# A change to a kernel

A Trainium2 kernel in raw Bass. Each change is traced through the code before it is run; then its result is given, and at the end why.

## The inputs

The reference program's inputs, by name, type and shape:

~~~text
L0_attn_x: float32 [16, 512, 128]
L0_attn_Wq: float32 [128, 128]
L0_attn_bq: float32 [128]
L0_attn_Wk: float32 [128, 128]
L0_attn_bk: float32 [128]
L0_attn_Wv: float32 [128, 128]
L0_attn_bv: float32 [128]
L0_attn_Wo: float32 [128, 128]
L0_attn_bo: float32 [128]
L0_ffn_gate_w: float32 [8, 128]
L0_ffn_w1: float32 [8, 512, 128]
L0_ffn_w2: float32 [8, 128, 512]
L0_ffn_w3: float32 [8, 512, 128]
~~~

## The kernel

This version passes the check below. Parts that the changes do not touch are left out, as marked.

~~~python
from contextlib import ExitStack
import numpy as np
import concourse.bass as bass
from concourse import mybir
P = 128
NB, L, D = 16, 512, 128
NH = 16
DK = D // NH
NT = NB * L
QC = L // P
HG = 4
NG = NH // HG
VW = 32
PARTS = 3
KR = PARTS * PARTS * DK
MR = 2
E, F = 8, 512
FC = F // P
HALVES = 2
TK = HALVES * P
REGION = NT + TK
FULL = 2 * NT // TK - (E - 1)
TILES = FULL + (2 * NT - FULL * TK) // P + E - 1
ROUTED = NB - 3
FIRST = 2 * ROUTED * L // TK - (E - 1)
ROW = 132
# ... lines 27 to 32 left out
def layer(nc, xT, x, wqT, wkT, wvT, woT, bq, bk, bv, bo, gateT, w1T, w3T, w2T, out):
# ... lines 34 to 37 left out
    rows_d = nc.dram_tensor("rows_d", [E * REGION + E * TK, ROW], f32).ap()
# ... lines 39 to 42 left out
    with ctx:
        def sb(name, shape, dt=f32):
            return ctx.enter_context(nc.sbuf_tensor(name + "_sb", shape, dt))
        def sem(name):
            return ctx.enter_context(nc.semaphore(name))
        regions = [sb(f"region{n}", [P, E * F]) for n in range(4)]
        QS = [regions[n][:, :].bitcast(bf16).rearrange("p (h q) -> p h q", h=NH) for n in (0, 1)]
        KS = [regions[n][:, :].bitcast(bf16).rearrange("p (h q) -> p h q", h=NH) for n in (2, 3)]
# ... lines 51 to 69 left out
        VE = [sb(f"values{n}", [P, QC, NH, VW]) for n in range(2)]
# ... lines 71 to 75 left out
        TN = sb("TN", [P, NG, L // VW, VW])
        recips = sb("recips", [P, 2, NG * QC * HG])
        T1, T2 = (sb(n, [P, NG, L // VW, DK]) for n in ("T1", "T2"))
        attn = sb("attn", [P, L // VW, NG, DK])
# ... lines 80 to 89 left out
        mags = sb("magnitudes", [P, QC, E])
        rank = sb("rank", [P, QC])
        H = sb("H", [P, 2, QC, E])
        Hs = sb("Hs", [P, QC, E])
        place = sb("place", [P, QC, E])
        dist = sb("dist", [P, 2, QC, E])
        absl = sb("absl", [P, QC, E])
        factor = sb("factor", [P, 2, QC, E])
        kept = sb("kept", [P, 2, QC, E])
        expd = sb("expd", [P, 2, QC, E])
        wsum = sb("wsum", [P, 2, QC])
        prefix = sb("prefix", [P, 2, QC, E])
        offs = sb("offs", [P, QC + 1, E])
        pos = [sb(f"pos{n}", [P, 2, QC], i32) for n in range(2)]
# ... lines 104 to 109 stand in the diff
        f_stats = sb("final_stats", [P, 2, QC, 6])
        partition = sb("partition", [P, 1])
        tab = sb("tab", [1, 5, TILES])
        tabc = sb("tabc", [1, 7, E])
        padded = sb("padded", [1, 2, 2 * E])
        tabi, end_i = sb("tabi", [1, E], i32), sb("end_i", [1, E], i32)
        row0_i = sb("row0_i", [1, TILES], i32)
        woff_i = sb("woff_i", [1, TILES], i32)
        def psum(name, banks):
            return ctx.enter_context(nc.psum_tensor(name, [P, banks, L], f32))
        mx_ps = [psum(f"mx_ps{n}", 2) for n in range(2)]
        ring_ps = [psum(f"ring_ps{n}", 1) for n in range(3)]
        acc_ps = psum("acc_ps", 1)
        def carve(n, at, words):
            return pt_flat[n][:, at:at + words]
        RING, YRING = 6, 3
        values_flat = VE[0][:, :, :, :].rearrange("p c h v -> p (c h v)")
        XG = [values_flat[:, n * HALVES * ROW:(n + 1) * HALVES * ROW].rearrange("p (w r) -> p w r", w=HALVES)
# ... lines 128 to 133 stand in the diff
        HH = [carve(0, at + n * FC * TK, FC * TK).rearrange("p (c q) -> p c q", c=FC) for n in range(2)]
        at += 2 * FC * TK
        YO = [carve(0, at + n * TK, TK).rearrange("p (w d) -> p w d", w=HALVES) for n in range(YRING)]
        W1T, W3T = ([t[:, :] for t in ts] for ts in (xT_sb, full))
        up_ps, lin_ps = (mx_ps[n][:, :, :].rearrange("p k (c q) -> p (k c) q", q=TK) for n in range(2))
        xgt_ps, y_ps = ring_ps[0][:, 0, :], ring_ps[1][:, 0, :]
        def tile_by_expert(first, last):
            words = (last - first) * E
            return [parts_flat[0][0:1, n * words:(n + 1) * words].rearrange("p (t e) -> p t e", e=E) for n in range(2)]
        FRING, RRING = 6, 4
        def carve3(n):
            return carve(1, n * L, L).rearrange("p (c d) -> p c d", c=QC)
        Y0, Y1 = ([carve3(FRING * k + n) for n in range(FRING)] for k in range(2))
        RES = [carve3(2 * FRING + n) for n in range(RRING)]
        sum_ps = [mx_ps[n // 2][:, n % 2, :] for n in range(4)]
        s_weights_qk, s_weights_qk_last = sem("weights_qk"), 16 * 2
        s_biases_qk = sem("biases_qk")
        s_weights, s_weights_last = sem("weights"), 16 * 8
        s_const, s_woh = sem("constants"), sem("halved_wo")
        s_pre, s_logits, s_mags = sem("gate_sum_step"), sem("logits_done"), sem("magnitudes_done")
        s_ones, s_const_dve = sem("rows_of_ones"), sem("constants_dve")
        s_pool_const, s_warm = sem("pool_constant"), sem("functions_loaded")
        s_xT, s_x = [sem(f"xT_loaded{n}") for n in range(2)], sem("x_loaded")
        s_split, s_split_step = sem("qk_split"), sem("qk_split_step")
        s_k0_split, s_k0_step = sem("first_k_split"), sem("first_k_split_step")
        s_parts_stored = [sem(f"{n}_parts_stored") for n in "qk"]
        s_qk_loaded, UNIT_LOADS = [sem(f"qk_loaded{n}") for n in range(2 * NG)], 16 * 2 * PARTS
        s_v_step = sem("values_without_key0")
        s_mx_ready, s_mx_done = sem("mx_ready"), sem("mx_done")
        s_m_split, s_m_split_step = sem("m_split"), sem("m_split_step")
        s_m_loaded = [sem(f"m_loaded{n}") for n in range(2)]
        s_ring_ready, s_ring_done = sem("ring_ready"), sem("ring_done")
        s_pv_ready, s_acc_drained = sem("pv_ready"), sem("acc_drained")
        s_norm, s_at = sem("norm_step"), sem("attn_transposed")
        s_xb, s_ysum = sem("x_plus_bo"), sem("residual_sum")
        s_ln, s_rstd = sem("ln_step"), sem("rstd_done")
        s_rt, s_expd, s_offs = sem("route_step"), sem("expd_done"), sem("offsets_step")
        s_sent_step, s_scattered = sem("sent_x"), sem("scattered")
        s_tab, s_tab_done = sem("table_step"), sem("table_done")
# ... lines 173 to 179 stand in the diff
        s_y_out = [sem(f"y_scattered{n}") for n in range(YRING)]
        s_f_in = [sem(f"final_loaded{n}") for n in range(FRING)]
        s_f_step, s_f_rstd, s_f_sum = sem("final_step"), sem("final_rstd"), sem("final_sum")
        s_f_norm = sem("final_norm")
        s_f_stored = [sem(f"final_stored{n}") for n in range(RRING)]
        s_f_vareps = sem("final_vareps")
        UNITS, STEPS = NB * NG, 2 * QC
        PERIODS = range(-3 * NG, NB * NG)
        def is_unit(u):
            return 0 <= u < UNITS
        def is_seq(b):
            return 0 <= b < NB
        BEHIND = {(0, 5): ("px", -2), (1, 3): ("v0", 1), (1, 5): ("v1", 1), (2, 3): ("wo0", -1), (2, 5): ("wo1", -1),
                  (3, 1): ("q", 3), (3, 5): ("k", 3)}
# ... lines 194 to 213 left out
        TAIL_RING = {(1, 1): ("px", NB - 2), (4, 0): ("wo0", NB - 1), (4, 1): ("wo1", NB - 1),
                     (15, 1): ("px", NB - 1)}
        TAIL = ring_count
        for what in TAIL_RING.values():
            ring_at[what] = ring_count
            ring_count += 1
        def bank_of(n):
            return ring_ps[n % 3 if n < TAIL else 2][:, 0, :]
        def qk_loaded(u):
            return s_qk_loaded[u % (2 * NG)], UNIT_LOADS * (u // (2 * NG) + 1)
        def split_no(b, which):
            return 2 * b + which - (b > 0)
        def split_done(b, which):
            return (s_k0_split, 1) if (b, which) == (0, 1) else (s_split, split_no(b, which) + 1)
        def halves(t):
# ... lines 229 to 234 stand in the diff
            return 0 <= t < TILES
        SPARE, SENT = 16, 16 * 2 * QC
        NORM, LN, RT, SENT_STEPS, OFFS = 6, 2 * QC, 20, QC + 3, QC + 1
        block = ctx.enter_context(nc.Block())
        @block.sync
        def _(sp):
            def load_xT(b):
                if is_seq(b - 2):
                    sp.wait_ge(s_ring_ready, ring_at["v1", b - 2] + 1)
                sp.dma_start(xT_sb[b % 2][:, :], xT[:, b * L:(b + 1) * L]).then_inc(s_xT[b % 2], 16)
            load_xT(0)
            for dst, src in ((wq_sb, wqT), (wk_sb, wkT)):
                sp.dma_start(dst[:, :], src).then_inc(s_weights_qk, 16)
            for dst, src in ((wvg_sb[:, 0:D], wvT), (gate_sb[:, :], gateT)):
                sp.dma_start(dst, src).then_inc(s_weights, 16)
            for j in range(HG):
                sp.dma_start(wo_sb[VW * j:VW * (j + 1), :],
# ... lines 252 to 258 left out
            def store_parts(b, which):
# ... lines 260 to 263 left out
                sp.dma_start(parts_d[b % 2, which].rearrange("t d (h q) -> (d h) t q", q=L),
                             qk_parts[which][:, :, :]).then_inc(s_parts_stored[which], 16)
            def load_qk(u):
                b, g = divmod(u, NG)
                if g == 0:
                    sp.wait_ge(s_parts_stored[0], 16 * (b + 1))
                    sp.wait_ge(s_parts_stored[1], 16 * (b + 1))
# ... lines 271 to 277 left out
                for a in range(PARTS):
# ... lines 279 to 282 left out
                    sp.dma_start(KS[b % 2][rows, HG * g:HG * (g + 1), :],
# ... lines 284 to 296 left out
            for p in PERIODS:
# ... lines 298 to 304 left out
                if g == 2:
                    if is_seq(b + 2):
                        store_parts(b + 2, 1)
                    if 2 < b + 3 < NB:
                        load_xT(b + 3)
                if (b, g) in ((-2, 2), (-1, 0)):
                    load_xT(b + 3)
                if is_unit(p + 6):
                    load_qk(p + 6)
                if UNITS - 2 * NG < p <= UNITS - NG:
                    load_weights(p - 1, s_w13, (W1, w1T), (W3, w3T))
                elif p > UNITS - NG:
                    load_weights(p - 1, s_w2, (W2, w2T))
            def pad_end(e):
                sp.wait_ge(s_ends, 1)
                end = sp.value_load(end_i[0:1, e:e + 1], min_val=0, max_val=E * REGION - TK)
                sp.dma_start(rows_d[bass.ds(end, P), :], padrow[:, :]).then_inc(s_pad, 16)
            load_x(NB - 1)
# ... lines 323 to 330 stand in the diff
                elif t == FIRST:
# ... lines 332 to 342 stand in the diff
            def final_load(b):
                if b >= FRING:
                    sp.wait_ge(s_f_sum, b - FRING + 1)
                for s, rows in enumerate((Y0, Y1)):
                    sp.dma_start(rows[b % FRING], y_f[s, b]).then_inc(s_f_in[b % FRING], 16)
            def final_store(b):
                sp.wait_ge(s_f_norm, b + 1)
                sp.dma_start(out_f[b], RES[b % RRING]).then_inc(s_f_stored[b % RRING], 16)
            for b in range(FRING):
                final_load(b)
            for b in range(NB + 3):
                if b + FRING < NB:
                    final_load(b + FRING)
                if b >= 3:
                    final_store(b - 3)
            for b in range(NB - RRING, NB):
                sp.wait_ge(s_f_stored[b % RRING], 16 * (b // RRING + 1))
        @block.tensor
        def _(pe):
# ... lines 362 to 366 left out
            def maxima(u, k):
# ... lines 368 to 374 left out
                for i in range(2):
                    c = 2 * (k % 2) + i
                    last = nc.tensor.matmul(mx_ps[n % 2][:, i, :], QS[b % 2][0:KR, h, P * c:P * (c + 1)],
                                            KS[b % 2][0:KR, h, :], start=True, stop=True)
                last.then_inc(s_mx_ready, 1)
            def scores(u, i):
# ... lines 381 to 385 left out
                nc.tensor.matmul(bank, KS[b % 2][0:KR + MR, h, P * c:P * (c + 1)],
                                 QS[b % 2][0:KR + MR, h, :], start=True, stop=True).then_inc(s_ring_ready, 1)
            def values(u, c):
                b, g = divmod(u, NG)
                if c == 0:
                    if u > 0:
                        pe.wait_ge(s_acc_drained, u)
                    pe.wait_ge(s_ring_done, ring_at["st", u, 15] + 1)
                    pe.wait_ge(s_v_step, 3 * (b + 1))
                for j in range(HG):
                    last = nc.tensor.matmul(acc_ps[VW * j:VW * (j + 1), 0, :], VE[b % 2][:, c, HG * g + j, :],
                                            PT[u % 2][:, j, c, :], start=(c == 0), stop=(c == QC - 1))
                if c == QC - 1:
                    last.then_inc(s_pv_ready, 1)
# ... lines 400 to 404 left out
            def behind(name, b):
                bank = ring_bank(name, b)
                if name == "q":
                    pe.wait_ge(s_xT[b % 2], 16 * (b // 2 + 1))
                    last = nc.tensor.matmul(bank, wq_sb[:, :], xT_sb[b % 2][:, :], start=True, stop=True)
                elif name == "k":
                    last = nc.tensor.matmul(bank, wk_sb[:, :], xT_sb[b % 2][:, :], start=True, stop=True)
                elif name == "gc":
# ... lines 413 to 417 left out
                    last = nc.tensor.transpose(bank[:, 2 * P:3 * P], bo_sb[:, :], ident[:, :])
                elif name == "gw":
                    pe.wait_ge(s_ring_done, ring_at["gc", b] + 1)
                    for n in range(2):
                        last = nc.tensor.matmul(bank[:, E * n:E * (n + 1)], ysum[:, n, :], wvg_sb[:, D:D + E],
                                                start=True, stop=True)
                elif name in ("v0", "v1"):
                    for i in range(QC // 2):
                        c = QC // 2 * int(name[1:]) + i
                        last = nc.tensor.matmul(bank[:, (D + E) * i:(D + E) * (i + 1)], xT_sb[b % 2][:, P * c:P * (c + 1)],
                                                wvg_sb[:, :], start=True, stop=True)
                elif name in ("wo0", "wo1"):
# ... lines 430 to 432 left out
                    for i in range(QC // 2):
                        c = QC // 2 * int(name[2:]) + i
                        last = nc.tensor.matmul(bank[:, (D + E) * i:(D + E) * (i + 1)], attnT[:, P * c:P * (c + 1)],
                                                wog_sb[:, :], start=True, stop=True)
                elif name == "px":
                    pe.wait_ge(s_rt, RT * b + 12)
                    nc.tensor.matmul(bank[:, 0:QC * E], upper[:, :], Hs[:, :, :], start=True, stop=True)
                    last = nc.tensor.matmul(bank[:, QC * E:2 * QC * E], ones[:, :], Hs[:, :, :],
                                            start=True, stop=True)
                last.then_inc(s_ring_ready, 1)
            pe.wait_ge(s_weights_qk, s_weights_qk_last)
            for p in PERIODS:
                b, g = divmod(p, NG)
                for k in range(STEPS):
# ... lines 447 to 449 left out
                        maxima(p + 2, k)
                    if p + 2 in (0, 1):
                        for n in range(2):
                            nc.tensor.matmul(acc_ps[:, 0, :], QS[0][0:KR, HG * (p + 2), 0:P],
                                             KS[0][0:KR, HG * (p + 2), :], start=True, stop=True)
                    if is_unit(p):
                        scores(p, 2 * k + 1)
                    if is_unit(p - 1) and k % 2 == 1:
                        values(p - 1, k // 2)
                    if k == 1 and is_unit(p + 1):
                        negmax_to_rows(p + 1)
                    if (p, k) in ONCE:
                        behind(*ONCE[p, k])
                    if (g, k) in BEHIND:
# ... lines 464 to 477 stand in the diff
                for c in range(FC):
                    n = P * halves(t)
                    last = nc.tensor.matmul(up_ps[:, c, 0:n], W1T[t % 2][:, P * c:P * (c + 1)], XGT[t % 2][:, 0:n],
                                            start=True, stop=True)
                last.then_inc(s_up, 1)
            def tile_lin(t):
                pe.wait_ge(s_w_copied, 2 * t + 2)
                if t >= 1:
                    pe.wait_ge(s_h, t)
                for c in range(FC):
                    n = P * halves(t)
                    last = nc.tensor.matmul(lin_ps[:, c, 0:n], W3T[t % 2][:, P * c:P * (c + 1)], XGT[t % 2][:, 0:n],
                                            start=True, stop=True)
                last.then_inc(s_lin, 1)
            def tile_down(t):
                if t == FIRST:
                    pe.wait_ge(s_tab_done, 3)
                expert = pe.value_load(woff_i[0:1, t:t + 1], min_val=0, max_val=(E - 1) * F)
                if t == 0:
                    pe.wait_ge(s_w2, 16 * NG)
                pe.wait_ge(s_h, t + 1)
                if t >= 2:
                    pe.wait_ge(s_y, t - 1)
                for w in range(halves(t)):
                    at = TK * (t % 2) + D * w
                    for c in range(FC):
                        last = nc.tensor.matmul(y_ps[:, at:at + D], HH[t % 2][:, c, P * w:P * (w + 1)],
                                                W2[:, bass.ds(expert + c * D, D)], start=(c == 0), stop=(c == FC - 1))
                last.then_inc(s_y_ready, 1)
            def beside(t, place):
                if t == 0:
                    for c in (0, 1) if place == 0 else (2, 3):
                        values(UNITS - 1, c)
                if (t, place) in TAIL_RING:
                    behind(*TAIL_RING[t, place])
# ... lines 513 to 529 stand in the diff
            for b in range(NB):
                pe.wait_ge(s_f_in[b % FRING], 16 * 2 * (b // FRING + 1))
                if b >= 4:
                    pe.wait_ge(s_f_norm, b - 3)
                for n, part in enumerate((Y0, Y1)):
                    last = nc.tensor.matmul(sum_ps[b % 4], ident[:, :], part[b % FRING].rearrange("p c d -> p (c d)"),
                                            start=(n == 0), stop=(n == 1))
                last.then_inc(s_f_sum, 1)
        @block.scalar
        def _(act):
            for dst, src in ((bq_sb, bq), (bk_sb, bk)):
                nc.scalar.dma_start(dst[:, :], src).then_inc(s_biases_qk, 16)
            act.wait_ge(s_pool_const, 1)
            nc.scalar.activation(warm[:, :], ones[:, 0:1], ACT.Identity).then_inc(s_warm, 1)
            act.wait_ge(s_biases_qk, 16 * 2)
            def ring_bank(*what):
                act.wait_ge(s_ring_ready, ring_at[what] + 1)
# ... lines 547 to 596 left out
            def load_first_queries(u):
                act.wait_ge(s_parts_stored[0], 16)
# ... lines 599 to 628 left out
                            behind(name, b + off)
                            if (name, b + off) == ("v1", 0):
                                for u in (2, 3):
                                    load_first_queries(u)
                    if (g, k) == (3, 6) and is_seq(b - 1):
                        magnitudes(b - 1)
                    if (g, k) == (0, 4) and is_seq(b - 2):
                        routing_exp(b - 2)
            def copy_weights(t):
                if t >= 2:
                    act.wait_ge(s_lin, t - 1)
                if t == FIRST:
                    act.wait_ge(s_tab_done, 3)
                expert = act.value_load(woff_i[0:1, t:t + 1], min_val=0, max_val=(E - 1) * F)
# ... lines 643 to 650 stand in the diff
            act.wait_ge(s_tab_done, 1)
# ... lines 652 to 659 stand in the diff
                act.wait_ge(s_up, t + 1)
                if t == 0:
# ... lines 662 to 669 stand in the diff
                    routing_exp(NB - 2 if t == 1 else NB - 1)
                for place in range(2):
                    if (t, place) in TAIL_RING:
                        behind(*TAIL_RING[t, place])
            for b in range(NB):
                act.wait_ge(s_f_rstd, 3 * (b + 1))
                if b >= RRING:
                    act.wait_ge(s_f_stored[b % RRING], 16 * (b // RRING))
                for c in range(QC):
                    last = nc.scalar.activation(RES[b % RRING][:, c, :], sum_ps[b % 4][:, P * c:P * (c + 1)], ACT.Identity,
                                                scale=f_rstd[:, b % 2, c:c + 1], bias=f_shift[:, b % 2, c:c + 1])
                last.then_inc(s_f_norm, 1)
        @block.vector
        def _(dve):
# ... lines 684 to 691 left out
            def clear(n):
# ... lines 693 to 695 left out
                cst(V.tensor_scalar(VE[n][:, 0, :, 2 * DK + 1], VE[n][:, 0, :, 2 * DK + 1], notkey0[:, 0:1],
                                    None, ALU.mult))
# ... lines 698 to 718 left out
            def sums_by_query(u):
# ... lines 720 to 723 left out
                V.transpose(TN[:, g, :, :].rearrange("p c v -> p (c v)"), acc_ps[:, 0, :]).then_inc(s_acc_drained, 1)
# ... lines 725 to 727 left out
            def reciprocals(b):
                dve.wait_ge(s_acc_drained, NG * (b + 1))
                V.scalar_tensor_tensor(out=r2, in0=z, scalar=1e-9, in1=z2, op0=ALU.mult, op1=ALU.max)\
# ... lines 731 to 755 left out
            def route(rb, part):
# ... lines 757 to 759 left out
                def best(s, step):
                    V.tensor_reduce(top[:, s, :], LL[:, s, :, :], axis=AXX, op=ALU.max).then_inc(s_rt, 1)
                    rt(step + 1)
                    V.scalar_tensor_tensor(out=dist[:, s, :, :], in0=LL[:, s, :, :], scalar=-1.0,
                                           in1=per_chunk(top[:, s, :]), op0=ALU.mult, op1=ALU.add).then_inc(s_rt, 1)
                def first_of_best(s, step):
                    rt(step)
                    V.scalar_tensor_tensor(out=absl[:, :, :], in0=dist[:, s, :, :], scalar=0.0, in1=rev[:, :, :],
                                           op0=ALU.is_equal, op1=ALU.mult).then_inc(s_rt, 1)
# ... lines 769 to 774 left out
                elif part == 1:
# ... lines 776 to 778 left out
                    V.scalar_tensor_tensor(out=L2, in0=H1, scalar=-BIG, in1=L1,
                                           op0=ALU.mult, op1=ALU.add).then_inc(s_rt, 1)
                    rt(6)
                    best(1, 6)
                elif part == 2:
# ... lines 784 to 787 left out
                    V.tensor_tensor(Hs[:, :, :], H1, H2, ALU.add).then_inc(s_rt, 1)
                elif part == 3:
# ... lines 790 to 793 left out
                    V.scalar_tensor_tensor(out=kept[:, :, :, :], in0=factor[:, :, :, :], scalar=JITTER2,
                                           in1=dist[:, :, :, :], op0=ALU.mult, op1=ALU.is_ge).then_inc(s_rt, 1)
                elif part == 4:
                    rt(14)
                    dve.wait_ge(s_expd, rb + 1)
                    V.tensor_tensor(factor[:, :, :, :], kept[:, :, :, :], expd[:, :, :, :], ALU.mult)\
                     .then_inc(s_rt, 1)
                    rt(15)
                    V.tensor_reduce(wsum[:, :, :], factor[:, :, :, :], axis=AXX, op=ALU.add).then_inc(s_rt, 1)
# ... lines 803 to 807 left out
                else:
                    dve.wait_ge(s_offs, OFFS * (rb + 1))
                    V.tensor_tensor(place[:, :, :], prefix[:, 0, :, :], offs[:, 0:QC, :], ALU.add).then_inc(s_rt, 1)
                    rt(18)
                    V.tensor_tensor(factor[:, :, :, :], H[:, :, :, :], per_choice(place[:, :, :]), ALU.mult)\
# ... lines 813 to 826 left out
            def running_sum():
                of, into = padded[:, 0, :], padded[:, 1, :]
                tb(V.tensor_copy(of[:, E:2 * E], tiles))
                for shift in (1, 2):
                    tb(V.tensor_tensor(into[:, E:2 * E], of[:, E:2 * E], of[:, E - shift:2 * E - shift], ALU.add))
                    of, into = into, of
                tb(V.tensor_tensor(cum, of[:, E:2 * E], of[:, E - 4:2 * E - 4], ALU.add))
            def tile_places(first, last):
                ge, gn = tile_by_expert(first, last)
                which = slice(first, last)
                no = tab[:, 4, 0:last - first]
                def by_tile(x):
                    return x.unsqueeze(1).to_broadcast([1, last - first, E])
                tb(V.tensor_scalar(move, tiles, -1.0, None, ALU.mult))
                tb(V.tensor_tensor(move, move, start, ALU.subtract))
                tb(V.tensor_tensor(move[:, 0:E - 1], move[:, 0:E - 1], start[:, 1:E], ALU.add))
                tb(V.tensor_tensor(ge, tile_no[:, 0:last - first].unsqueeze(2).to_broadcast([1, last - first, E]),
                                   by_tile(cum), ALU.is_ge))
                tb(V.tensor_reduce(expert[:, which], ge, axis=AXX, op=ALU.add))
                tb(V.tensor_tensor(gn, ge, by_tile(move), ALU.mult))
                tb(V.tensor_reduce(no, gn, axis=AXX, op=ALU.add))
            def tile_rows(first, last, rows):
                which = slice(first, last)
                no = tab[:, 4, 0:last - first]
                tb(V.tensor_tensor(no, tile_no[:, 0:last - first], no, ALU.add))
                tb(V.tensor_tensor(no, no, start[:, 0:1].to_broadcast([1, last - first]), ALU.add))
                tb(V.tensor_scalar(row0[:, which], expert[:, which], float(REGION), None, ALU.mult))
                tb(V.scalar_tensor_tensor(out=row0[:, which], in0=no, scalar=float(rows), in1=row0[:, which],
                                          op0=ALU.mult, op1=ALU.add))
                tb(V.tensor_copy(row0_i[:, which], row0[:, which]))
                tb(V.tensor_scalar(woff[:, which], expert[:, which], float(E - 1), float(F), ALU.min, ALU.mult))
                V.tensor_copy(woff_i[:, which], woff[:, which]).then_inc(s_tab_done, 1)
            def take(n):
# ... lines 860 to 862 left out
                tb(V.tensor_tensor(taken, taken, upto, ALU.add))
            def first_tables():
                dve.wait_ge(s_parts_stored[0], 16 * NB)
# ... lines 866 to 870 left out
                whole_tiles(cnt, TK)
                running_sum()
                tile_places(0, FIRST)
                tile_rows(0, FIRST, TK)
                take(FIRST)
            def full_by_expert():
                tb(V.tensor_tensor(cnt, offs[0:1, QC, :], eoff[0:1, :], ALU.subtract))
                whole_tiles(cnt, TK)
# ... lines 879 to 881 left out
            def rest_by_expert():
                tb(V.tensor_scalar_add(cnt, cnt, float(P - 1)))
                whole_tiles(cnt, P)
                tb(V.tensor_scalar(start, taken, float(HALVES), None, ALU.mult))
                tb(V.tensor_tensor(tiles, tiles, start, ALU.subtract))
                running_sum()
            for p in PERIODS:
                b, g = divmod(p, NG)
                for k in range(STEPS):
# ... lines 891 to 906 left out
                    if (p, k) == (UNITS - 2, 2):
                        first_tables()
            def tail(t):
                if t == 0:
                    sums_by_query(UNITS - 2)
                    route(NB - 2, 0)
                    route(NB - 2, 1)
                elif t == 1:
                    sums_by_query(UNITS - 1)
                    reciprocals(NB - 1)
                    route(NB - 2, 2)
                    route(NB - 2, 3)
                elif t == 2:
                    route(NB - 2, 4)
                elif t == 3:
                    attn_to_rows(NB - 1)
                elif t == 4:
                    route(NB - 2, 5)
                elif t == 6:
                    ln_stats(NB - 1)
                    ln_moments(NB - 1)
                elif t in (12, 13):
                    route(NB - 1, 2 * (t - 12))
                    route(NB - 1, 2 * (t - 12) + 1)
                elif t == 15:
                    route(NB - 1, 4)
                elif t == 19:
                    route(NB - 1, 5)
                elif t == 20:
                    V.tensor_copy(end_i[:, :], offs[0:1, QC, :]).then_inc(s_ends, 1)
                elif t == 22:
                    full_by_expert()
                elif t == 24:
                    tile_places(FIRST, FULL)
                elif t == 26:
                    tile_rows(FIRST, FULL, TK)
                elif t == 28:
                    take(FULL - FIRST)
                elif t == 30:
                    rest_by_expert()
                elif t == 32:
# ... lines 948 to 956 stand in the diff
                    for w in range(halves(t - 1)):
                        at = TK * ((t - 1) % 2) + D * w
                        row = XG[(t - 1) % RING][:, w, :]
                        last = V.scalar_tensor_tensor(out=YO[(t - 1) % YRING][:, w, :], in0=y_ps[:, at:at + D],
# ... lines 961 to 972 stand in the diff
                    dve.wait_ge(s_f_step, 2 * QC * (b - 1))
                for c in range(QC):
                    V.bn_stats(f_stats[:, b % 2, c, :], sum_ps[b % 4][:, P * c:P * (c + 1)]).then_inc(s_f_step, 1)
                if b >= 2:
                    dve.wait_ge(s_f_rstd, 3 * (b - 1))
                for c in range(QC):
                    dve.wait_ge(s_f_step, 2 * QC * b + c + 1)
                    V.bn_aggr(f_meanvar[:, b % 2, c, :], f_stats[:, b % 2, c, :]).then_inc(s_f_step, 1)
                dve.wait_ge(s_f_step, 2 * QC * (b + 1))
                V.tensor_scalar(f_vareps[:, b % 2, :], f_meanvar[:, b % 2, :, 1], EPS, None, ALU.add)\
                 .then_inc(s_f_vareps, 1)
        @block.gpsimd
        def _(pool):
            G = nc.gpsimd
# ... lines 987 to 996 left out
            cst(G.tensor_scalar(centre[:, :], ident[:, :], -1.0 / D, 2.0, ALU.add, ALU.mult))
# ... lines 998 to 1000 left out
            cst(G.iota(eoff[:, :], pattern=[[REGION // 64, E]], base=0, channel_multiplier=0,
                       allow_small_or_imprecise_dtypes=True))
            cst(G.tensor_scalar(eoff[:, :], eoff[:, :], 64.0, None, ALU.mult))
# ... lines 1004 to 1008 left out
            cst(G.iota(tab[:, 0, :], pattern=[[1, TILES]], base=0, channel_multiplier=0,
# ... lines 1010 to 1021 left out
            def split_qk(b, which):
# ... lines 1023 to 1025 left out
                if b > 0:
                    pool.wait_ge(s_parts_stored[which], 16 * b)
# ... lines 1028 to 1034 left out
            def values_without_key0(b):
# ... lines 1036 to 1039 left out
                G.tensor_tensor(VEb[:, :, :, 0:DK], VEb[:, :, :, DK:2 * DK],
                                bv_sb[:, :].rearrange("p (h d) -> p h d", h=NH).unsqueeze(1)
                                           .to_broadcast([P, QC, NH, DK]), ALU.add).then_inc(s_v_step, 1)
                pool.wait_ge(s_v_step, 3 * b + 1)
                G.tensor_scalar(VEb[:, 0, :, DK:2 * DK], VEb[:, 0, :, 0:DK], notkey0[:, 0:1], None,
                                ALU.mult).then_inc(s_v_step, 1)
                G.tensor_copy(VEb[:, 1:QC, :, DK:2 * DK], VEb[:, 1:QC, :, 0:DK]).then_inc(s_v_step, 1)
            def normalise(b):
# ... lines 1048 to 1050 left out
                def per_head(n):
                    return recips[:, n, :].unsqueeze(2).to_broadcast([P, NG * L // VW, DK])
                pool.wait_ge(s_norm, NORM * b + 3)
                G.tensor_tensor(by_head(T1), SUMS[:, :, 0:DK], per_head(0), ALU.mult).then_inc(s_norm, 1)
                G.tensor_tensor(by_head(T2), SUMS[:, :, DK:2 * DK], per_head(1), ALU.mult).then_inc(s_norm, 1)
# ... lines 1056 to 1058 left out
                G.tensor_tensor(attn[:, :, :, :].rearrange("p c g d -> p g c d"), T1[:, :, :, :], T2[:, :, :, :],
                                ALU.add).then_inc(s_norm, 1)
            def add_bo(b):
# ... lines 1062 to 1064 left out
                G.tensor_tensor(x_sb[:, :, :], x_sb[:, :, :],
                                bo_sb[:, :].unsqueeze(1).to_broadcast([P, QC, D]), ALU.add).then_inc(s_xb, 1)
            def residual(b):
# ... lines 1068 to 1070 left out
                G.tensor_tensor(pregate[:, :, :], attn_out[:, :, D:D + E], xgate[b % 3][:, :, :], ALU.add)\
# ... lines 1072 to 1075 left out
                G.tensor_tensor(ysum[:, :, :], attn_out[:, :, 0:D], x_sb[:, :, :], ALU.add).then_inc(s_ysum, 1)
            def inverse_deviation(b):
                pool.wait_ge(s_ln, LN * (b + 1))
                G.tensor_scalar(rstd[:, :], meanvar[:, :, 1], EPS, 4.0, ALU.add, ALU.mult).then_inc(s_rstd, 1)
                pool.wait_ge(s_rstd, 2 * b + 1)
                pool.wait_ge(s_pre, 2 * b + 1)
                G.tensor_tensor(pregate[:, :, :], pregate[:, :, :],
                                bog_sb[:, :].unsqueeze(1).to_broadcast([P, QC, E]), ALU.add).then_inc(s_pre, 1)
# ... lines 1084 to 1089 left out
                G.tensor_tensor(LL[:, 0, :, :], pregate[:, :, :],
                                rstd[:, :].unsqueeze(2).to_broadcast([P, QC, E]), ALU.mult).then_inc(s_logits, 1)
            def send_x(b):
# ... lines 1093 to 1096 left out
                for c in range(QC):
                    G.tensor_scalar(first[:, c, :], ysum[:, c, :], meanvar[:, c, 0:1], rstd[:, c:c + 1],
                                    ALU.subtract, ALU.mult).then_inc(s_sent_step, 1)
# ... lines 1100 to 1104 left out
                G.tensor_scalar(dest[:, :, :], dest[:, :, :], float(L), None, ALU.add).then_inc(s_sent_step, 1)
            def count_rows(b):
# ... lines 1107 to 1114 left out
                for c in range(QC):
                    pool.wait_ge(s_offs, OFFS * b + 1 + c)
                    G.tensor_tensor(offs[:, c + 1, :], offs[:, c, :], prefix[:, 1, c, :], ALU.add).then_inc(s_offs, 1)
            def scatter(b, s, chunks=range(QC)):
                pool.wait_ge(s_rt, RT * (b + 1))
                pool.wait_ge(s_sent_step, SENT_STEPS * (b + 1))
                for c in chunks:
                    G.indirect_dma_start(rows_d, bass.IndirectOffsetOnAxis(ap=pos[b % 2][:, s, c:c + 1], axis=0),
                                         XE[b % 2][:, c, s, :], None).then_inc(s_scattered, 16)
            r = E * REGION
            G.dma_start(rows_d[r:r + E * TK, :].rearrange("(e p) w -> p e w", p=P),
                        padrow[:, :].unsqueeze(1).to_broadcast([P, E * HALVES, ROW])).then_inc(s_scattered, 16)
            for p in PERIODS:
# ... lines 1128 to 1155 left out
                if g == 3:
                    if is_seq(b - 1):
                        send_x(b - 1)
                    if b == NB - 1:
# ... lines 1160 to 1163 left out
            def tail(t):
                b = NB - 1
                if t == 0:
                    add_bo(b)
                elif t == 1:
                    normalise(b)
                elif t == 2:
                    count_rows(b - 1)
                elif t == 5:
                    residual(b)
                elif t == 7:
                    inverse_deviation(b)
                elif t == 17:
                    send_x(b)
                elif t == 18:
                    count_rows(b)
                elif 20 <= t < 20 + 2 * QC:
                    scatter(b, *chunk(t - 20))
                if 6 <= t < 6 + 2 * QC:
                    scatter(b - 1, *chunk(t - 6))
            for t in range(TILES):
                tail(t)
                pool.wait_ge(s_y, t + 1)
                for w in range(halves(t)):
                    G.indirect_dma_start(y_d, bass.IndirectOffsetOnAxis(
                        ap=XG[t % RING][:, w, D:D + 1].bitcast(i32), axis=0), YO[t % YRING][:, w, :], None,
                        bounds_check=2 * NT - 1, oob_is_err=False).then_inc(s_y_out[t % YRING], 16)
            for b in range(NB):
# ... lines 1192 to 1195 left out
                G.tensor_scalar(f_negmean[:, n, :], f_meanvar[:, n, :, 0], -1.0, None, ALU.mult).then_inc(s_f_rstd, 1)
# ... lines 1197 to 1199 left out
                G.tensor_tensor(f_shift[:, n, :], f_negmean[:, n, :], f_rstd[:, n, :], ALU.mult).then_inc(s_f_rstd, 1)
# ... lines 1201 to 1205 left out
def kernel(**inputs):
# ... lines 1207 to 1229 left out
    return r.results[0]["out"].reshape(NB, L, D)
~~~

## The check

Each version is built for the chip and then run in the instruction-level simulator with its race detector on. The run must end, and the outputs must be finite and agree with the reference within bounds. A version can fail by a data race, a semaphore race, a deadlock, NaN or inf, wrong values, a read of memory that it has not written, or a refusal by the build. The simulator fills memory that was never written with NaN and refuses most reads of bytes that still belong to an earlier tile.

## Change 1, to the kernel above

~~~diff
--- before.py
+++ after.py
@@ -104,6 +104,7 @@
         dest = sb("dest", [P, 2, QC])
         XE = [sb(f"sent{n}", [P, QC, 2, ROW]) for n in range(2)]
         padrow = sb("padrow", [P, ROW])
+        row_blocks = sb("row_blocks", [P, 2 * TK])
         f_meanvar = sb("final_meanvar", [P, 2, QC, 2])
         f_vareps, f_negmean, f_rstd, f_shift = (sb(f"final_{n}", [P, 2, QC])
                                                 for n in ("vareps", "negmean", "rstd", "shift"))
@@ -128,6 +129,9 @@
               for n in range(RING)]
         parts_flat = [t[:, :, :].rearrange("p t q -> p (t q)").bitcast(f32) for t in qk_parts]
         XGT = [parts_flat[1][:, n * TK:(n + 1) * TK] for n in range(2)]
+        XB = [row_blocks[:, 0:TK], row_blocks[:, TK:2 * TK],
+              values_flat[:, RING * HALVES * ROW:RING * HALVES * ROW + TK], parts_flat[1][:, 2 * TK:3 * TK]]
+        BRING = len(XB)
         at = 0
         SG = [carve(0, at + n * FC * TK, FC * TK).rearrange("p (c q) -> p c q", c=FC) for n in range(2)]
         at += 2 * FC * TK
@@ -173,7 +177,8 @@
         s_ends, s_pad = sem("expert_ends"), sem("padding_stored")
         s_w13, s_w2 = sem("expert_weights_in"), sem("expert_weights_out")
         s_xg = [sem(f"xg_loaded{n}") for n in range(RING)]
-        s_xgt_ready, s_xgt = sem("xgt_ready"), sem("xgt_drained")
+        s_xb_in = [sem(f"row_blocks_loaded{n}") for n in range(BRING)]
+        s_turned, s_xgt_ready, s_xgt = sem("rows_turned"), sem("xgt_ready"), sem("xgt_drained")
         s_up, s_lin, s_silu, s_h = sem("up_ready"), sem("lin_ready"), sem("silu_done"), sem("h_done")
         s_w_copied = sem("tile_weights_copied")
         s_y_ready, s_y = sem("y_ready"), sem("y_drained")
@@ -229,6 +234,8 @@
             return HALVES if t < FULL else 1
         def rows_in(t):
             return s_xg[t % RING], 16 * (t // RING + 1)
+        def blocks_in(t):
+            return s_xb_in[t % BRING], 16 * (P // VW) * (t // BRING + 1)
         def rows_out(t):
             return s_y_out[t % YRING], 16 * sum(halves(n) for n in range(t % YRING, t + 1, YRING))
         def is_tile(t):
@@ -323,8 +330,26 @@
             sp.wait_ge(s_scattered, SPARE + SENT * ROUTED)
             sp.wait_ge(s_tab_done, 1)
             sp.wait_ge(s_pv_ready, UNITS - NG)
+            def first_row(t):
+                return sp.value_load(row0_i[0:1, t:t + 1], min_val=0, max_val=E * REGION + (E - 1) * TK)
+            def load_blocks(t):
+                if t >= BRING:
+                    sp.wait_ge(s_turned, t - BRING + 1)
+                elif t == BRING - 1:
+                    sp.wait_ge(s_parts_stored[1], 16 * NB)
+                row = first_row(t)
+                for i in range(P // VW):
+                    sp.dma_start(XB[t % BRING][VW * i:VW * (i + 1), :].rearrange("s (j r) -> s j r", r=VW),
+                                 rows_d[bass.ds(row, TK), VW * i:VW * (i + 1)].rearrange("(j s) r -> s j r", s=VW))\
+                      .then_inc(s_xb_in[t % BRING], 16)
+            def load_rows(t):
+                if t >= RING:
+                    sp.wait_ge(*rows_out(t - RING))
+                row = first_row(t)
+                sp.dma_start(XG[t % RING][:, 0:halves(t), :], rows_d[bass.ds(row, P * halves(t)), :]
+                             .rearrange("(w p) r -> p w r", p=P)).then_inc(s_xg[t % RING], 16)
             for t in range(TILES):
-                if t == RING:
+                if t == BRING:
                     load_weights(UNITS - 1, s_w2, (W2, w2T))
                 elif RING + 21 <= t < RING + 21 + E:
                     pad_end(t - RING - 21)
@@ -332,11 +357,11 @@
                     sp.wait_ge(s_scattered, SPARE + SENT * NB)
                     sp.wait_ge(s_pad, 16 * E)
                     sp.wait_ge(s_tab_done, 3)
-                if t >= RING:
-                    sp.wait_ge(*rows_out(t - RING))
-                row = sp.value_load(row0_i[0:1, t:t + 1], min_val=0, max_val=E * REGION + (E - 1) * TK)
-                sp.dma_start(XG[t % RING][:, 0:halves(t), :], rows_d[bass.ds(row, P * halves(t)), :]
-                             .rearrange("(w p) r -> p w r", p=P)).then_inc(s_xg[t % RING], 16)
+                if t < FULL:
+                    load_blocks(t)
+                for n in range(t - 2 if t <= FULL else t, t - 1 if t < FULL else t + 1):
+                    if is_tile(n):
+                        load_rows(n)
             for t in range(TILES - YRING, TILES):
                 sp.wait_ge(*rows_out(t))
             sp.wait_ge(s_pv_ready, UNITS)
@@ -464,14 +489,17 @@
                         name, off = BEHIND[g, k]
                         if is_seq(b + off):
                             behind(name, b + off)
-            def tile_in(t):
+            def small_tile_in(t):
                 pe.wait_ge(*rows_in(t))
                 for w in range(halves(t)):
                     last = nc.tensor.transpose(xgt_ps[:, TK * (t % 2) + P * w:TK * (t % 2) + P * (w + 1)],
                                                XG[t % RING][:, w, 0:P], ident[:, :])
                 last.then_inc(s_xgt_ready, 1)
             def tile_up(t):
-                pe.wait_ge(s_xgt, t + 1)
+                if t < FULL:
+                    pe.wait_ge(s_turned, t + 1)
+                else:
+                    pe.wait_ge(s_xgt, t - FULL + 1)
                 pe.wait_ge(s_w_copied, 2 * t + 1)
                 if t >= 1:
                     pe.wait_ge(s_silu, t)
@@ -513,17 +541,16 @@
             pe.wait_ge(s_tab_done, 1)
             pe.wait_ge(s_ring_done, TAIL)
             pe.wait_ge(s_mx_done, STEPS * UNITS)
-            tile_in(0)
             for t in range(TILES + 1):
                 if is_tile(t):
                     tile_up(t)
                 beside(t, 0)
-                if is_tile(t + 1):
-                    tile_in(t + 1)
+                if FULL <= t + 1 < TILES:
+                    small_tile_in(t + 1)
+                if is_tile(t):
+                    tile_lin(t)
                 if is_tile(t - 1):
                     tile_down(t - 1)
-                if is_tile(t):
-                    tile_lin(t)
                 beside(t, 1)
             for n in range(IDLE):
                 nc.tensor.matmul(acc_ps[:, 0, :], KS[1][:, 0, 0:P], KS[1][:, 0, :], start=True, stop=True)
@@ -643,8 +670,8 @@
                 for to, held in ((W1T, W1), (W3T, W3)):
                     nc.scalar.activation(to[t % 2], held[:, bass.ds(expert, F)], ACT.Copy, scale=2.0)\
                       .then_inc(s_w_copied, 1)
-            def tile_in(t):
-                act.wait_ge(s_xgt_ready, t + 1)
+            def small_tile_in(t):
+                act.wait_ge(s_xgt_ready, t - FULL + 1)
                 n = P * halves(t)
                 nc.scalar.activation(XGT[t % 2][:, 0:n], xgt_ps[:, TK * (t % 2):TK * (t % 2) + n], ACT.Copy)\
                   .then_inc(s_xgt, 1)
@@ -652,8 +679,6 @@
             act.wait_ge(s_w13, 16 * 2 * NG)
             act.wait_ge(*split_done(NB - 1, 1))
             copy_weights(0)
-            act.wait_ge(s_parts_stored[1], 16 * NB)
-            tile_in(0)
             for t in range(TILES):
                 if is_tile(t + 1):
                     copy_weights(t + 1)
@@ -662,8 +687,8 @@
                     act.wait_ge(s_pv_ready, UNITS - 1)
                 n = P * halves(t)
                 nc.scalar.activation(SG[t % 2][:, :, 0:n], up_ps[:, :, 0:n], ACT.Silu).then_inc(s_silu, 1)
-                if is_tile(t + 1):
-                    tile_in(t + 1)
+                if FULL <= t + 1 < TILES:
+                    small_tile_in(t + 1)
                 if t == 10:
                     magnitudes(NB - 1)
                 if t in (1, 13):
@@ -948,9 +973,29 @@
                     tile_places(FULL, TILES)
                 elif t == 34:
                     tile_rows(FULL, TILES, P)
+            def turn_rows(t):
+                dve.wait_ge(*blocks_in(t))
+                if t == 0:
+                    dve.wait_ge(s_parts_stored[1], 16 * NB)
+                if t >= 2:
+                    dve.wait_ge(s_lin, t - 1)
+                V.transpose(XGT[t % 2][:, :], XB[t % BRING]).then_inc(s_turned, 1)
+            turn_rows(0)
             for t in range(TILES + 1):
-                tail(t)
+                if t == 0:
+                    tail(t)
+                if t + 1 < FULL:
+                    turn_rows(t + 1)
+                if t > 0:
+                    tail(t)
+                if is_tile(t):
+                    dve.wait_ge(s_silu, t + 1)
+                    dve.wait_ge(s_lin, t + 1)
+                    n = P * halves(t)
+                    V.tensor_tensor(HH[t % 2][:, :, 0:n], lin_ps[:, :, 0:n], SG[t % 2][:, :, 0:n], ALU.mult)\
+                     .then_inc(s_h, 1)
                 if is_tile(t - 1):
+                    dve.wait_ge(*rows_in(t - 1))
                     dve.wait_ge(s_y_ready, t)
                     if t - 1 >= YRING:
                         dve.wait_ge(*rows_out(t - 1 - YRING))
@@ -961,12 +1006,6 @@
                                                       scalar=row[:, D + 1:D + 2], in1=row[:, 0:D],
                                                       op0=ALU.mult, op1=ALU.add)
                     last.then_inc(s_y, 1)
-                if is_tile(t):
-                    dve.wait_ge(s_silu, t + 1)
-                    dve.wait_ge(s_lin, t + 1)
-                    n = P * halves(t)
-                    V.tensor_tensor(HH[t % 2][:, :, 0:n], lin_ps[:, :, 0:n], SG[t % 2][:, :, 0:n], ALU.mult)\
-                     .then_inc(s_h, 1)
             for b in range(NB):
                 dve.wait_ge(s_f_sum, b + 1)
                 if b >= 2:
~~~

### Trace

1. Hunks in the diff's order.
 - `row_blocks`: new SBUF tile of 512 fp32 columns.
 - `XB`: four slots in `row_blocks` (two), the tail of `values_flat`, and `parts_flat[1]`. `BRING` is 4.
 - New semaphores `s_xb_in[4]` and `s_turned`, and the helper `blocks_in`.
 - SP: `load_blocks`, lagged `load_rows`, and `load_weights` at t == 4.
 - PE: `tile_in` is kept only for t >= FULL, `tile_up` waits on `s_turned`, and `tile_lin(t)` comes before `tile_down(t-1)`.
 - ACT: `tile_in` is kept only for small tiles.
 - DVE: `turn_rows`, the `HH` multiply moved ahead of the y addition, and a new `rows_in` wait.

2. Constants: FULL = 64-7 = 57, TILES = 57+14+7 = 78, FIRST = 52-7 = 45. `row_blocks` adds 2 KiB per partition, which is small. `values_flat` has 4*16*32 = 2048 words; XG ends at 6*2*132 = 1584 and `XB[2]` at 1840. `parts_flat[1]` has 3*512 bf16 = 768 fp32 words; XGT ends at 512 and `XB[3]` at 768. All fit.

3. Is the transpose layout right? `XB` partition 32i+s, column 32j+r holds row 32j+s, feature 32i+r. The Trainium skill's VectorE page says the VectorE transpose acts on independent 32x32 blocks. Output partition 32i+r, column 32j+s is therefore feature 32i+r of row 32j+s, which is the XGT layout the matmuls want. Both DMA sides are [32, 8, 32]. The operands are SBUF fp32.

4. Who owned the `XB` bytes first? `XB[2]` is old `VE[0]`, last read by unit 59; SP waits `sp.wait_ge(s_pv_ready, UNITS - NG)`, which is 60. `XB[3]` lies over the K parts; `load_blocks(3)` waits `s_parts_stored[1], 16 * NB`. XGT also lies there, and `turn_rows(0)` waits for the same count. Closed.

5. Semaphore counts: four DMAs of 16 make 64 per tile, matching `16 * (P // VW) * (t // BRING + 1)`. Slot reuse at t = 4 waits `s_turned >= 1`, after turn 0 waited for the full 64. A later tile's increments cannot fill an earlier count. Closed.

6. Row loads: t = 2 loads 0, t = 56 loads 54, t = 57 runs range(55, 58), t = 58 loads 58. None is missed. `load_rows(n)` waits `rows_out(n-6)`. DVE now waits `rows_in(t-1)` before reading XG, and Pool's index read follows `s_y`. At t = 45 the scatter, pad and table waits precede `load_blocks(45)` and later loads. Closed.

7. Is there a deadlock at the start? SP reaches `load_weights` at t == 4 after blocks 0..3 and rows 0,1, without waiting on `s_turned`. The inside of `load_weights` is left out. DVE runs turn 0, tail 0, turn 1, then waits for silu and lin. PE runs up(0), `values(63)` c 0,1, lin(0), c 2,3. `values(63)` needs `s_acc_drained` 63 from tail(0), which precedes h(0). Tail(1) needs `s_pv_ready` 64, which PE gives in its trip 0. No cycle shows there.

8. Middle trip t: DVE's turn(t+1) waits `s_lin >= t`, given by lin(t-1). PE lin(t) needs h(t-1), down(t-1) needs h(t-1), and h(t) needs lin(t). y(t-1) needs down(t-1), and rows t-1 come from SP trip t+1, whose block load needs turn t-3. All are available. Pool's tail still advances on y(t-1) in DVE trip t, as its consumers need.

9. Reuse of XGT: turn(t+1) overwrites the buffer of tile t-1 after `s_lin >= t`. PE matmuls complete in program order, so up(t-1) is also finished. At the crossing, ACT writes XGT[1] for tile 57 after PE's transpose, which follows lin(55). Closed.

10. Reuse of HH and SG after the swap: h(t) overwrites HH[t%2], read by down(t-2). In DVE trip t-1, y(t-2) waited `s_y_ready >= t-1`, so down(t-2) is complete. SG[t%2] is rewritten after up(t), which follows lin(t-1), which waited `s_h >= t-1`, so h(t-2) is complete. Closed.

11. `lin_ps`: lin(t+1) waits `s_h >= t+1`. `up_ps` waits `s_silu`. `xgt_ps` for small tiles: the transpose of tile 58 follows up(57), which waits `s_xgt >= 1`, so ACT has drained the bank. These are ordered per bank.

12. `y_ps` is one 512-word bank, `ring_ps[1][:, 0, :]`; tile parity picks a 256-column half. Does down(t) writing one half stay ordered with y(t-1) reading the other? Before, DVE ran y(t-1) and then h(t), and down(t) waits `s_h, t + 1`. The reader therefore finished first, although the explicit wait `s_y, t - 1` covers only y(t-2).

13. After the change DVE trip t is turn(t+1), h(t), y(t-1). Take t = 10. PE down(10) waits `s_h >= 11` and `s_y >= 9`. h(10) satisfies the first and y(8) the second. y(9) is issued after h(10), and nothing down(10) waits for covers it.

14. Does another path cover y(9)? PE before down(10) runs up(11) and lin(11). up(11) waits `s_turned >= 12`, raised by turn(11) at the head of DVE trip 10, before h(10). It also waits `s_silu >= 11` and `s_w_copied >= 23`; ACT's chain rests on `s_up` and `s_lin`. lin(11) waits `s_h >= 11`. None follows y(9). So PE may write columns 0:256 of the bank while DVE reads 256:512 on all partitions.

15. The bytes are disjoint, so a byte-only test would see nothing. The Trainium skill's PSUM page states that a TensorE write and a VectorE read in one bank and quadrant collide even at disjoint columns, and that PSUM is to be guarded by bank and quadrant. In ordinary timing up(11) and lin(11) put distance between y(9) and down(10), but that is duration, not order. A slow `rows_in(9)` or `rows_out(6)` wait delays y(9) past h(10) while PE goes on.

16. Remaining: block loads end at row + 256, and the bound E*REGION+(E-1)*TK plus 256 stays inside `rows_d`. Final `sum_ps` use follows the drained tail through the y scatters. No second fault appears.

17. The block transpose, buffer aliases and counts hold. The one fault found is the `y_ps` bank: moving h(t) ahead of y(t-1) removed the only order between DVE's read and PE's next write. The forecast is a PSUM bank conflict reported as a race. The remaining doubt is whether disjoint columns, kept apart by timing in an ordinary run, are reported.

Verdict before the run: it fails with a data race (chance of passing: 36 in 100).

### Result

The version failed with a data race.

~~~text
PsumBankConflict: PSUM bank conflict (core 0): PE WRITE(ring_ps1) and the earlier DVE READ(ring_ps1) both use PSUM bank 5, partitions 0-31, and nothing orders them: the earlier instruction is DVE instruction #1105 and engine PE is only synchronized with DVE instructions through #1103.
Prior Instruction I-20641 : DVE TensorScalarPtr out=[dt.float32@probs0_sb_set+4224:[[8192, 128], [1, 128]]] in=[dt.float32@ring_ps1_set+128:[[512, 128], [1, 128]], dt.float32@values0_sb_set+261:[[2048, 128], [1, 1]], dt.float32@values0_sb_set+132:[[2048, 128], [1, 128]]] op0=AluOpType.mult reverse0=False op1=AluOpType.add reverse1=False apply_transpose=False is_tensor_scalar_addr=False is_scalar_tensor_tensor=True is_tensor_tensor_scan=False negate_second_output=False  update:S[y_drained]++1
Current Instruction I-9671 :  PE Matmult out=[dt.float32@ring_ps1_set+256:[[512, 128], [1, 128]]] in=[dt.float32@region1_sb_set:R[PE_tmp_9669][[4096, 128], [1, 128]], dt.float32@probs0_sb_set+3072:[[8192, 128], [1, 128]]] start_tensor_calc=True stop_tensor_calc=False tile_size=(128, 128) tile_position=(0, 0) 
~~~

## Trying a fix

Steps 12 to 15 found this. The DVE read of `ring_ps1` at +128, updating `y_drained`, fits y(0)'s second half; the PE write at +256 fits down(1), whose `if t >= 2` skips `s_y`. DVE #1103 is likely h(1), #1105 the uncovered read. A repair here is to make down(t) await y(t-1).

~~~diff
--- before.py
+++ after.py
@@ -525,6 +525,6 @@
                     pe.wait_ge(s_w2, 16 * NG)
                 pe.wait_ge(s_h, t + 1)
-                if t >= 2:
-                    pe.wait_ge(s_y, t - 1)
+                if t >= 1:
+                    pe.wait_ge(s_y, t)
                 for w in range(halves(t)):
                     at = TK * (t % 2) + D * w
~~~

`s_y >= t` is reached only when y(t-1) has finished, so down(t) cannot meet that read in the bank. No cycle appears: y(t-1) needs h(t), hence lin(t), and down(t-1), all issued by PE before down(t); its row loads and scatters depend on earlier tiles. HH, SG and XGT reuse stays covered. The remaining risk is a second fault in left-out lines, such as the late weight load, that the early stop concealed. Chance of passing: 86 in 100.

The patched version passed the check.

The pass confirms that y(t-1) before down(t) closes the reported conflict and that no deadlock or second fault follows in this run; the patched version was not run on a chip. The patch cures the fault. The overlap of down(t) with the y(t-1) read that it removes is the fault itself, so the new order on DVE stays. Issuing y(t-1) before h(t) on DVE again would also make down(t) await y(t-1), through `s_h`, at the cost of that part of the change.

## Why change 1 failed

The rule is in the message and on the Trainium skill's PSUM page: a TensorE write and a VectorE read in one bank and quadrant collide even at disjoint columns. In the passing kernel DVE issued the addition for tile t-1 before the `HH` multiply of tile t, so `s_h` implied it. On a chip, harm would follow whenever the two overlap in time (not run).

The trace in hindsight. Steps 12 to 14 decided it and hold. Recounted, the constants 57, 78 and 45, the buffer ends 1584, 1840 and 768, and the waits for tile 10 also hold. The trace worked tile 10; the printed pair is likely tiles 0 and 1, where even the weaker `s_y` wait was absent. Step 7 rested on left-out lines: the inside of `load_weights`, and the wait in tail(1), whose 64 is a guess. The failing result settles the doubt of step 17: disjoint columns of one bank are reported. The pass of the patched version bears out step 16, which found no second fault.

To carry over. When two instructions on one engine are swapped, list what a semaphore of the one moved earlier had implied about the other; for PSUM, test the remaining order by bank and quadrant, not by columns.
